# A change to a kernel

A Trainium2 kernel in Tile for eight cores. Each change is traced through the code before it is run; then its result is given, and at the end why.

## The inputs

From the reference program:

~~~python
kernel_name = 'mk_xattn_ffn_d1_seqx_r4_1576ee'
_drawn_inputs = setup_float32
def setup_float32(seed: int=0):
    np.random.seed(seed)
    _w = jnp.asarray
    def _rec_inputs():
        import jax
        import jax.numpy as jnp
        _rk = jax.random.key(0)
        x = 7.22e-05 + 1 * jax.random.normal(jax.random.fold_in(_rk, 1), (32, 128, 512), jnp.float32)
        _lenS = 128 - jax.random.randint(jax.random.fold_in(_rk, 7), (32,), 0, max(1, 128 // 4) + 1, jnp.int32)
        _lenS2 = 128 - jax.random.randint(jax.random.fold_in(_rk, 8), (32,), 0, max(1, 128 // 4) + 1, jnp.int32)
        _ctx_2048P = jax.random.normal(jax.random.fold_in(_rk, 11), (32, 16, 512), jnp.float32)
        _ctx_2048c = jax.random.dirichlet(jax.random.fold_in(_rk, 511), 0.3 * jnp.ones((16,), jnp.float32), (32, 128))
        _ctx_2048t = jnp.einsum('bsk,bkd->bsd', _ctx_2048c, _ctx_2048P)
        _ctx_2048t = _ctx_2048t * jax.lax.rsqrt(jnp.mean(jnp.square(_ctx_2048t)) + 1e-12) * 0.953939
        ctx_2048 = 4.13588e-05 + 0.999923 * (_ctx_2048t + 0.3 * jax.random.normal(jax.random.fold_in(_rk, 611), (32, 128, 512), jnp.float32))
        return (x, ctx_2048)
    x, ctx_2048 = _rec_inputs()
    def _L0_xattn_setup():
        import jax, jax.numpy as jnp
        import numpy as np
        N_HEAD = 8
        key = jax.random.key(0)
        k1, k2, k3 = jax.random.split(key, 3)
        b, d, m = (4, 256, 512)
        c, n = (256, 512)
        q = jax.random.normal(k1, (b, d, m), dtype=jnp.float32)
        k = jax.random.normal(k2, (d // d * b, d, n), dtype=jnp.float32).reshape(b, d, n)
        v = jax.random.normal(k3, (b, c, n), dtype=jnp.float32)
        return {'q': q, 'k': k, 'v': v}
    _L0_xattn_all = _L0_xattn_setup()
    _L0_xattn_in = {k: v for k, v in _L0_xattn_all.items() if k in ()}
    del _L0_xattn_all
    def _L0_ffn_setup():
        import jax, jax.numpy as jnp
        import numpy as np
        DIM = 512
        HIDDEN = 2048
        NUM_EXPERTS = 2
        BATCH, SEQ = (4, 256)
        key = jax.random.key(0)
        k1, k2, k3, k4 = jax.random.split(key, 4)
        x = jax.random.normal(k1, (BATCH, SEQ, DIM), dtype=jnp.float32)
        w_router = jax.random.normal(k2, (NUM_EXPERTS, DIM), dtype=jnp.float32) * (1.0 / np.sqrt(DIM))
        w_fc = jax.random.normal(k3, (NUM_EXPERTS, HIDDEN, DIM), dtype=jnp.float32) * (1.0 / np.sqrt(DIM))
        w_proj = jax.random.normal(k4, (NUM_EXPERTS, DIM, HIDDEN), dtype=jnp.float32) * (1.0 / np.sqrt(HIDDEN))
        return {'x': x, 'w_router': w_router, 'w_fc': w_fc, 'w_proj': w_proj}
    _L0_ffn_all = _L0_ffn_setup()
    _L0_ffn_in = {k: v for k, v in _L0_ffn_all.items() if k in ('w_router', 'w_fc', 'w_proj')}
    del _L0_ffn_all
    return {'x': x, 'ctx_2048': ctx_2048, 'L0_ffn_w_router': _L0_ffn_in['w_router'], 'L0_ffn_w_fc': _L0_ffn_in['w_fc'], 'L0_ffn_w_proj': _L0_ffn_in['w_proj']}
def setup_float32(seed=0):
    import zlib
    import numpy as np
    out = dict(_drawn_inputs(seed))
    spreads = {}
    factors = {}
    for name, (base, spread) in spreads.items():
        noise = np.random.default_rng([zlib.crc32(name.encode()), seed]).standard_normal(out[name].shape)
        drawn = base * np.exp(spread * noise) if base else spread * noise
        out[name] = jnp.asarray(drawn.astype(out[name].dtype))
    for name, factor in factors.items():
        out[name] = (out[name] * factor).astype(out[name].dtype)
    return out
def setup_inputs():
    return {k: jnp.asarray(v).astype(jnp.bfloat16) for k, v in setup_float32(0).items()}
~~~

## The kernel

This version passes the check below.

~~~python
from concourse import mybir
import concourse.bass as bass
BF = mybir.dt.bfloat16
F32 = mybir.dt.float32
I32 = mybir.dt.int32
A = mybir.AluOpType
AF = mybir.ActivationFunctionType
AX = mybir.AxisListType
GROUPS = [list(range(8))]
EPS = 1e-5
NB = 4
def input_shard_spec():
    h8 = ("core_a", "core_b", "hbm")
    return {
        "x": (h8, None, None),
        "ctx_2048": (h8, None, None),
        "L0_ffn_w_fc": (None, h8, None),
        "L0_ffn_w_proj": (None, None, h8),
    }
def kernel(tc, ins, outs):
    nc = tc.nc
    x, ctx = ins["x"], ins["ctx_2048"]
    wr, wfc, wpj = ins["L0_ffn_w_router"], ins["L0_ffn_w_fc"], ins["L0_ffn_w_proj"]
    out = outs[0]
    with (
        tc.sbuf_pool(name="const", bufs=1) as cp,
        tc.sbuf_pool(name="work", bufs=2) as wk,
        tc.sbuf_pool(name="epool", bufs=4) as ep,
        tc.psum_pool(name="ps_s", bufs=1) as ps_s,
        tc.psum_pool(name="ps_uz", bufs=1) as ps_uz,
        tc.psum_pool(name="ps_f", bufs=2) as ps_f,
    ):
        xn = cp.tile([128, NB, 512], BF, name="xn")
        cn = cp.tile([128, NB, 512], BF, name="cn")
        nc.sync.dma_start(out=cn[:, 0, :], in_=ctx[0])
        nc.scalar.dma_start(out=xn[:, 0, :], in_=x[0])
        nc.sync.dma_start(out=cn[:, 1:4, :], in_=ctx[1:4].rearrange("b s d -> s b d"))
        nc.scalar.dma_start(out=xn[:, 1:4, :], in_=x[1:4].rearrange("b s d -> s b d"))
        wfn = cp.tile([128, 2, 2, 512], BF, name="wfn")
        wpn = cp.tile([128, 2, 4, 256], BF, name="wpn")
        for e in range(2):
            nc.sync.dma_start(out=wfn[:, e], in_=wfc[e].rearrange("(a p) d -> p a d", p=128))
        for e in range(2):
            nc.sync.dma_start(out=wpn[:, e], in_=wpj[e].rearrange("(c p) h -> p c h", p=128))
        wrb = cp.tile([128, 2, 512], BF, name="wrb")
        nc.sync.dma_start(out=wrb[:], in_=wr[:, :].unsqueeze(0).broadcast_to([128, 2, 512]))
        ident = cp.tile([128, 128], BF, name="ident")
        nc.gpsimd.memset(ident[:], 1.0)
        nc.gpsimd.affine_select(out=ident[:], in_=ident[:], compare_op=A.is_equal, fill=0.0,
                                base=0, pattern=[[-1, 128]], channel_multiplier=1)
        pidx = cp.tile([128, 1], I32, name="pidx")
        nc.gpsimd.iota(pidx[:], pattern=[[0, 1]], base=0, channel_multiplier=1)
        pbit = cp.tile([128, 1], I32, name="pbit")
        nc.vector.tensor_scalar(pbit[:], pidx[:], 16, None, op0=A.bitwise_and)
        pbf = cp.tile([128, 1], F32, name="pbf")
        nc.vector.tensor_copy(pbf[:], pbit[:])
        mE = cp.tile([128, 1], F32, name="mE")
        mO = cp.tile([128, 1], F32, name="mO")
        nc.vector.tensor_scalar(mE[:], pbf[:], -1.0 / 16, 1.0, op0=A.mult, op1=A.add)
        nc.vector.tensor_scalar(mO[:], pbf[:], 1.0 / 16, None, op0=A.mult)
        mhalf = cp.tile([128, 1], F32, name="mhalf")
        nc.gpsimd.memset(mhalf[:], -0.5)
        vT = cp.tile([128, NB, 4, 8, 17], BF, name="vT")
        nc.gpsimd.memset(vT[:, :, :, :, 16:17], 1.0)
        tri = cp.tile([128, 128], BF, name="tri")
        nc.gpsimd.memset(tri[:], 1.0)
        nc.gpsimd.affine_select(out=tri[:], in_=tri[:], compare_op=A.is_ge, fill=0.0,
                                base=0, pattern=[[1, 128]], channel_multiplier=-1)
        ones = cp.tile([128, 128], BF, name="ones")
        nc.gpsimd.memset(ones[:], 1.0)
        colid = cp.tile([128, 128], F32, name="colid")
        nc.gpsimd.iota(colid[:], pattern=[[1, 128]], base=1, channel_multiplier=0, allow_small_or_imprecise_dtypes=True)
        tp1 = cp.tile([128, 1], F32, name="tp1")
        nc.vector.tensor_copy(tp1[:], pidx[:])
        tm = cp.tile([128, 1], F32, name="tm")
        nc.vector.tensor_scalar(tm[:], tp1[:], -1.0, 128.0, op0=A.mult, op1=A.add)
        nc.vector.tensor_scalar(tp1[:], tp1[:], 1.0, None, op0=A.add)
        zTs = [cp.tile([128, 4, 129], BF, name=f"zT{i}") for i in range(2)]
        for zt in zTs:
            nc.gpsimd.memset(zt[:, :, 0:1], 0.0)
        q = cp.tile([128, NB, 512], BF, name="q")
        kEO = cp.tile([128, NB, 2, 512], BF, name="kEO")
        def stats(src, tag):
            st = wk.tile([128, 6], F32, name="st" + tag)
            mv = wk.tile([128, 2], F32, name="mv" + tag)
            ve = wk.tile([128, 1], F32, name="ve" + tag)
            rs = wk.tile([128, 1], F32, name="rs" + tag)
            nc.vector.bn_stats(out=st[:], in_=src)
            nc.vector.bn_aggr(out=mv[:], in_=st[:])
            nc.vector.tensor_scalar(ve[:], mv[:, 1:2], EPS, None, op0=A.add)
            nc.gpsimd.tensor_tensor(rs[:], ve[:], mhalf[:], op=A.pow)
            return mv, rs
        def prep(b):
            mv, rs = stats(xn[:, b, :], "1")
            nc.vector.tensor_scalar(q[:, b, :], xn[:, b, :], mv[:, 0:1], rs[:, 0:1], op0=A.subtract, op1=A.mult)
            nc.vector.tensor_scalar(kEO[:, b, 0, :], cn[:, b, :], mE[:, 0:1], None, op0=A.mult)
            nc.vector.tensor_scalar(kEO[:, b, 1, :], cn[:, b, :], mO[:, 0:1], None, op0=A.mult)
            vt = ps_f.tile([128, 4, 8, 16], BF, name="vt", tag="f")
            for i in range(4):
                nc.tensor.transpose(vt[:, i].rearrange("p h c -> p (h c)"), cn[:, b, 128 * i:128 * i + 128], ident[:])
            nc.vector.tensor_copy(vT[:, b, :, :, 0:16].rearrange("p i h c -> p (i h) c"), vt[:].rearrange("p i h c -> p (i h) c"))
        wmine = cp.tile([128, 4, 1024], BF, name="wmine")
        wev = [cp.tile([128, 8, 1024], BF, name=f"wev{i}") for i in range(4)]
        def weights():
            k = 0
            for part in range(4):
                e = part % 2
                for half in range(2):
                    pt = ps_f.tile([128, 512], BF, name="wt", tag="f")
                    for s in range(4):
                        t = half * 4 + s
                        if part < 2:
                            dc, a = t // 2, t % 2
                            src = wfn[:, e, a, 128 * dc:128 * dc + 128]
                        else:
                            a, dc = t // 4, t % 4
                            src = wpn[:, e, dc, 128 * a:128 * a + 128]
                        nc.tensor.transpose(pt[:, 128 * s:128 * s + 128], src, ident[:])
                    nc.vector.tensor_copy(wmine[:, part, 512 * half:512 * half + 512], pt[:])
        def fcT(e, hid, dc):
            r, a = hid // 2, hid % 2
            return wev[e][:, r, dc * 256 + a * 128:dc * 256 + a * 128 + 128]
        def pjT(e, hid, dc):
            r, a = hid // 2, hid % 2
            return wev[2 + e][:, r, a * 512 + dc * 128:a * 512 + dc * 128 + 128]
        pvt = {}
        rT = {}
        def qk_exp(banks, which):
            n = len(banks)
            S = ps_s.tile([128, 3 if which == 0 else 2, 512], F32, name=f"S{which}")
            for k, (b, par, i, g) in enumerate(banks):
                nc.tensor.matmul(S[:, k, :], lhsT=kEO[32 * g:32 * g + 32, b, par, 128 * i:128 * i + 128],
                                 rhs=q[32 * g:32 * g + 32, b, :], start=True, stop=True)
            e = ep.tile([128, 3 if which == 0 else 2, 512], BF, name=f"e{which}")
            nc.scalar.activation(e[:, 0:n, :], S[:, 0:n, :], AF.Exp, scale=0.25)
            return e
        def pv(banks, e):
            for k, (b, par, i, g) in enumerate(banks):
                first, last = (i, g) == (0, 0), (i, g) == (3, 3)
                if first:
                    pvt[0] = ps_uz.tile([128, 4, 4, 17], F32, name="pv")
                acc = pvt[0]
                for mt in range(4):
                    nc.tensor.matmul(acc[:, mt, g, :], lhsT=e[:, k, 128 * mt:128 * mt + 128], rhs=vT[:, b, i, 2 * g + par, :],
                                     start=first and mt == 0, stop=last and mt == 3, skip_group_check=True)
                if last:
                    if par == 0:
                        rT[b] = wk.tile([128, 4, 4, 2, 16], BF, name="rT")
                    rz = wk.tile([128, 16], F32, name="rz")
                    nc.vector.reciprocal(rz[:].rearrange("p (m g) -> p m g", m=4), acc[:, :, :, 16])
                    nc.vector.tensor_tensor(rT[b][:, :, :, par, :].rearrange("p m g c -> p (m g) c"), acc[:, :, :, 0:16].rearrange("p m g c -> p (m g) c"),
                                            rz[:].unsqueeze(2).broadcast_to([128, 16, 16]), op=A.mult)
        wdc = cp.tile([128, 512], F32, name="wdc")
        def router_setup():
            nc.vector.tensor_tensor(wdc[:], wrb[:, 1, :], wrb[:, 0, :], op=A.subtract)
            sm = wk.tile([128, 1], F32, name="sm")
            nc.vector.reduce_sum(sm[:], wdc[:], axis=AX.X)
            nc.vector.tensor_scalar(sm[:], sm[:], 1.0 / 512, None, op0=A.mult)
            nc.vector.tensor_scalar(wdc[:], wdc[:], sm[:, 0:1], None, op0=A.subtract)
        def ffn(b):
            rp = ps_f.tile([128, 4, 128], BF, name="rp", tag="f")
            for mt in range(4):
                nc.tensor.transpose(rp[:, mt, :], rT[b][:, mt].rearrange("p g r c -> p (g r c)"), ident[:])
            x1 = wk.tile([128, 512], F32, name="x1")
            nc.vector.tensor_tensor(x1[:], rp[:].rearrange("p a b -> p (a b)"), xn[:, b, :], op=A.add)
            yield
            mv, rs = stats(x1[:], "2")
            z = wk.tile([128, 512], BF, name="z")
            nc.vector.tensor_scalar(z[:], x1[:], mv[:, 0:1], rs[:, 0:1], op0=A.subtract, op1=A.mult)
            junk = wk.tile([128, 512], F32, name="junk")
            d0 = wk.tile([128, 1], F32, name="d0")
            nc.vector.scalar_tensor_tensor(junk[:], x1[:], rs[:, 0:1], wdc[:], op0=A.mult, op1=A.mult, accum_out=d0[:])
            e1 = wk.tile([128, 1], F32, name="e1")
            nc.vector.tensor_scalar(e1[:], d0[:], 0.0, None, op0=A.is_gt)
            e1b = wk.tile([128, 1], BF, name="e1b")
            nc.vector.tensor_copy(e1b[:], e1[:])
            base = wk.tile([128, 1], F32, name="base")
            nc.vector.scalar_tensor_tensor(base[:], e1[:], tm[:, 0:1], tp1[:], op0=A.mult, op1=A.add)
            cs = ps_f.tile([128, 2], F32, name="cs", tag="f")
            nc.tensor.matmul(cs[:, 0:1], lhsT=tri[:], rhs=e1b[:], start=True, stop=True)
            nc.tensor.matmul(cs[:, 1:2], lhsT=ones[:], rhs=e1b[:], start=True, stop=True)
            nI = wk.tile([1, 2], I32, name="nI")
            nc.vector.tensor_scalar(nI[:, 0:1], cs[0:1, 1:2], -1.0, 129.0, op0=A.mult, op1=A.add)
            nc.vector.tensor_scalar(nI[:, 1:2], cs[0:1, 1:2], 1.0, None, op0=A.max)
            slot = wk.tile([128, 1], F32, name="slot")
            nc.vector.tensor_tensor(slot[:], base[:], cs[:, 0:1], op=A.subtract)
            P = wk.tile([128, 128], BF, name="P")
            nc.vector.tensor_scalar(P[:], colid[:], slot[:, 0:1], None, op0=A.is_equal)
            r0, r1 = nc.tensor.shape_register(4 + 2 * (b % 2)), nc.tensor.shape_register(5 + 2 * (b % 2))
            N0 = nc.tensor.value_load(nI[0:1, 0:1], min_val=1, max_val=129)
            N1 = nc.tensor.value_load(nI[0:1, 1:2], min_val=1, max_val=128)
            nc.tensor.move_shape([r0, r1], [[(1, N0)], [(-1, N1)]])
            zp = ps_f.tile([128, 4, 128], F32, name="zp", tag="f")
            for dc in range(4):
                nc.tensor.matmul(zp[:, dc, :], lhsT=z[:, 128 * dc:128 * dc + 128], rhs=P[:], start=True, stop=True)
            zT = zTs[b % 2]
            nc.vector.tensor_copy(zT[:, :, 1:129], zp[:])
            yield
            pp = ps_f.tile([128, 128], BF, name="pp", tag="f")
            nc.tensor.transpose(pp[:], P[:], ident[:])
            PT = wk.tile([128, 128], BF, name="PT")
            nc.vector.tensor_copy(PT[:], pp[:])
            nab = wk.tile([128, 1], F32, name="nab")
            nc.vector.tensor_scalar(nab[:], d0[:], -1.0, None, op0=A.mult)
            nc.vector.tensor_tensor(nab[:], nab[:], d0[:], op=A.min)
            pe = wk.tile([128, 1], F32, name="pe")
            nc.scalar.activation(pe[:], nab[:], AF.Exp)
            nc.vector.tensor_scalar(pe[:], pe[:], 1.0, None, op0=A.add)
            pw = wk.tile([128, 1], F32, name="pw")
            nc.vector.reciprocal(pw[:], pe[:])
            def dyn(ap):
                return [(1, ap[:, ::-1].shape_from_register(r1)), (0, ap.shape_from_register(r0))]
            aT = wk.tile([128, 16, 129], BF, name="aT")
            for h0 in range(0, 16, 3):
                nh = min(3, 16 - h0)
                h = ps_f.tile([128, 3, 129], F32, name="h", tag="f")
                for hh in range(nh):
                    for e, o in dyn(h[:, hh, :]):
                        for dc in range(4):
                            nc.tensor.matmul(o, lhsT=fcT(e, h0 + hh, dc), rhs=dyn(zT[:, dc, :])[1 - e][1], start=(dc == 0), stop=(dc == 3))
                hf = h[:, 0:nh, :].rearrange("p a b -> p (a b)")
                rl = wk.tile([128, 387], BF, name="rl")
                nc.scalar.activation(rl[:, 0:nh * 129], hf, AF.Relu, scale=0.5)
                lk = wk.tile([128, 387], BF, name="lk")
                nc.vector.scalar_tensor_tensor(lk[:, 0:nh * 129], hf, 0.5, rl[:, 0:nh * 129], op0=A.mult, op1=A.add)
                nc.vector.tensor_tensor(aT[:, h0:h0 + nh, :].rearrange("p a b -> p (a b)"), lk[:, 0:nh * 129], lk[:, 0:nh * 129], op=A.mult)
                yield
            yT = wk.tile([128, 4, 129], BF, name="yT")
            for dp in range(2):
                y = ps_f.tile([128, 2, 129], F32, name="y", tag="f")
                for dd in range(2):
                    for e, o in dyn(y[:, dd, :]):
                        for hid in range(16):
                            nc.tensor.matmul(o, lhsT=pjT(e, hid, 2 * dp + dd), rhs=dyn(aT[:, hid, :])[1 - e][1], start=(hid == 0), stop=(hid == 15))
                    yield
                nc.vector.tensor_copy(yT[:, 2 * dp:2 * dp + 2, :], y[:])
            ys = ps_f.tile([128, 4, 128], BF, name="ys", tag="f")
            for dc in range(4):
                nc.tensor.transpose(ys[:, dc, :], yT[:, dc, 1:129], ident[:])
            yb = wk.tile([128, 512], BF, name="yb")
            nc.vector.tensor_copy(yb[:], ys[:].rearrange("p a b -> p (a b)"))
            o = ps_f.tile([128, 512], F32, name="o", tag="f")
            nc.tensor.matmul(o[:], lhsT=PT[:], rhs=yb[:], start=True, stop=True)
            x2 = wk.tile([128, 512], BF, name="x2")
            nc.vector.scalar_tensor_tensor(x2[:], o[:], pw[:, 0:1], x1[:], op0=A.mult, op1=A.add)
            yield
            gath = wk.tile([128, 8, 512], BF, name="gath")
            with tc.collective(replica_groups=GROUPS, shared_outs=[gath[:]], sems=1) as cc:
                cc.remote_dma_broadcast_einops(gath[:], x2[:], remote_sem=cc.sems[0], repeat="R p f -> S p R f")
                cc.wait_inc(cc.sems[0], 16, acquire=[gath[:]])
            nc.sync.dma_start(out=out.rearrange("(r b) s d -> b s r d", b=NB)[b], in_=gath[:])
        prep(0)
        router_setup()
        gens = []
        def pump(n):
            for _ in range(n):
                if gens:
                    try:
                        next(gens[0])
                    except StopIteration:
                        gens.pop(0)
        seq = [(b, par, i, g) for b in range(NB) for par in range(2) for i in range(4) for g in range(4)]
        tiles = []
        p = 0
        while p < len(seq):
            n = min(3 if len(tiles) % 2 == 0 else 2, len(seq) - p)
            tiles.append(seq[p:p + n])
            p += n
        pend = []
        prepped = 0
        for t, banks in enumerate(tiles):
            e = qk_exp(banks, t % 2)
            pend.append((banks, e))
            if t == 0:
                weights()
                with tc.collective(replica_groups=GROUPS, shared_outs=[w[:] for w in wev], sems=4) as cc:
                    for w in range(4):
                        cc.remote_dma_broadcast_einops(wev[w][:], wmine[:, w, :], remote_sem=cc.sems[w], repeat="R p f -> S p R f")
                    for w in range(4):
                        cc.wait_inc(cc.sems[w], 16, acquire=[wev[w][:]])
            b, par, i, g = banks[-1]
            if prepped == b and (par, i) >= (1, 0) and b + 1 < NB:
                prep(b + 1)
                prepped = b + 1
            if len(pend) > 2:
                bk, ee = pend.pop(0)
                pv(bk, ee)
                if bk[-1][1:] == (1, 3, 3) or any(k[1:] == (1, 3, 3) for k in bk):
                    gens.append(ffn(bk[0][0]))
            pump(1)
        while pend:
            bk, ee = pend.pop(0)
            pv(bk, ee)
            if any(k[1:] == (1, 3, 3) for k in bk):
                gens.append(ffn(bk[0][0]))
            pump(1)
        while gens:
            pump(1)
~~~

## The check

Each version is built for the chip and then run in the instruction-level simulator with its race detector on. The run must end, and the outputs must be finite and agree with the reference within bounds. A version can fail by a data race, a semaphore race, a deadlock, NaN or inf, wrong values, a read of memory that it has not written, or a refusal by the build. The simulator fills memory that was never written with NaN and refuses most reads of bytes that still belong to an earlier tile. Tile gives a tile its slot at its first write; tiles of one tag take their slots in the order in which the code first writes them, while other ready work may be reordered; a deadlock over slots is found when the kernel is built.

## Change 1, to the kernel above

~~~diff
--- before.py
+++ after.py
@@ -9,6 +9,7 @@
 GROUPS = [list(range(8))]
 EPS = 1e-5
 NB = 4
+ET = mybir.EngineType
 def input_shard_spec():
     h8 = ("core_a", "core_b", "hbm")
     return {
@@ -24,7 +25,7 @@
     out = outs[0]
     with (
         tc.sbuf_pool(name="const", bufs=1) as cp,
-        tc.sbuf_pool(name="work", bufs=2) as wk,
+        tc.sbuf_pool(name="work", bufs=3) as wk,
         tc.sbuf_pool(name="epool", bufs=4) as ep,
         tc.psum_pool(name="ps_s", bufs=1) as ps_s,
         tc.psum_pool(name="ps_uz", bufs=1) as ps_uz,
@@ -32,17 +33,19 @@
     ):
         xn = cp.tile([128, NB, 512], BF, name="xn")
         cn = cp.tile([128, NB, 512], BF, name="cn")
-        nc.sync.dma_start(out=cn[:, 0, :], in_=ctx[0])
-        nc.scalar.dma_start(out=xn[:, 0, :], in_=x[0])
-        nc.sync.dma_start(out=cn[:, 1:4, :], in_=ctx[1:4].rearrange("b s d -> s b d"))
-        nc.scalar.dma_start(out=xn[:, 1:4, :], in_=x[1:4].rearrange("b s d -> s b d"))
+        nc.sync.dma_start(out=xn[:, 0, :], in_=x[0])
+        nc.scalar.dma_start(out=cn[:, 0, :], in_=ctx[0])
+        warm = cp.tile([128, 1], F32, name="warm")
+        nc.vector.memset(warm[:], 0.0)
+        wrb = cp.tile([128, 2, 512], BF, name="wrb")
         wfn = cp.tile([128, 2, 2, 512], BF, name="wfn")
         wpn = cp.tile([128, 2, 4, 256], BF, name="wpn")
         for e in range(2):
             nc.sync.dma_start(out=wfn[:, e], in_=wfc[e].rearrange("(a p) d -> p a d", p=128))
         for e in range(2):
             nc.sync.dma_start(out=wpn[:, e], in_=wpj[e].rearrange("(c p) h -> p c h", p=128))
-        wrb = cp.tile([128, 2, 512], BF, name="wrb")
+        nc.sync.dma_start(out=xn[:, 1:4, :], in_=x[1:4].rearrange("b s d -> s b d"))
+        nc.sync.dma_start(out=cn[:, 1:4, :], in_=ctx[1:4].rearrange("b s d -> s b d"))
         nc.sync.dma_start(out=wrb[:], in_=wr[:, :].unsqueeze(0).broadcast_to([128, 2, 512]))
         ident = cp.tile([128, 128], BF, name="ident")
         nc.gpsimd.memset(ident[:], 1.0)
@@ -78,6 +81,13 @@
         zTs = [cp.tile([128, 4, 129], BF, name=f"zT{i}") for i in range(2)]
         for zt in zTs:
             nc.gpsimd.memset(zt[:, :, 0:1], 0.0)
+        nc.scalar.activation(warm[:], warm[:], AF.Exp)
+        held = [0]
+        def falloc(shape, dt, name):
+            held[0] += 1
+            return ps_f.tile(shape, dt, name=name, tag="f")
+        def ffree():
+            held[0] -= 1
         q = cp.tile([128, NB, 512], BF, name="q")
         kEO = cp.tile([128, NB, 2, 512], BF, name="kEO")
         def stats(src, tag):
@@ -92,21 +102,25 @@
             return mv, rs
         def prep(b):
             mv, rs = stats(xn[:, b, :], "1")
-            nc.vector.tensor_scalar(q[:, b, :], xn[:, b, :], mv[:, 0:1], rs[:, 0:1], op0=A.subtract, op1=A.mult)
             nc.vector.tensor_scalar(kEO[:, b, 0, :], cn[:, b, :], mE[:, 0:1], None, op0=A.mult)
             nc.vector.tensor_scalar(kEO[:, b, 1, :], cn[:, b, :], mO[:, 0:1], None, op0=A.mult)
-            vt = ps_f.tile([128, 4, 8, 16], BF, name="vt", tag="f")
+            yield 0, 700, 1
+            nc.vector.tensor_scalar(q[:, b, :], xn[:, b, :], mv[:, 0:1], rs[:, 0:1], op0=A.subtract, op1=A.mult)
+            vt = falloc([128, 4, 8, 16], BF, "vt")
             for i in range(4):
                 nc.tensor.transpose(vt[:, i].rearrange("p h c -> p (h c)"), cn[:, b, 128 * i:128 * i + 128], ident[:])
+            yield 300, 300
             nc.vector.tensor_copy(vT[:, b, :, :, 0:16].rearrange("p i h c -> p (i h) c"), vt[:].rearrange("p i h c -> p (i h) c"))
+            ffree()
+            yield 0, 0
         wmine = cp.tile([128, 4, 1024], BF, name="wmine")
         wev = [cp.tile([128, 8, 1024], BF, name=f"wev{i}") for i in range(4)]
         def weights():
-            k = 0
             for part in range(4):
                 e = part % 2
                 for half in range(2):
-                    pt = ps_f.tile([128, 512], BF, name="wt", tag="f")
+                    yield 0, 0, 1
+                    pt = falloc([128, 512], BF, "wt")
                     for s in range(4):
                         t = half * 4 + s
                         if part < 2:
@@ -116,7 +130,22 @@
                             a, dc = t // 4, t % 4
                             src = wpn[:, e, dc, 128 * a:128 * a + 128]
                         nc.tensor.transpose(pt[:, 128 * s:128 * s + 128], src, ident[:])
+                    yield 300, 300
                     nc.vector.tensor_copy(wmine[:, part, 512 * half:512 * half + 512], pt[:])
+                    ffree()
+            with tc.collective(replica_groups=GROUPS, shared_outs=[w[:] for w in wev], sems=4) as cc:
+                for w in range(4):
+                    cc.remote_dma_broadcast_einops(wev[w][:], wmine[:, w, :], remote_sem=cc.sems[w], repeat="R p f -> S p R f")
+                for w in range(4):
+                    cc.wait_inc(cc.sems[w], 16, acquire=[wev[w][:]])
+            yield 0, 2000
+            nc.vector.tensor_tensor(wdc[:], wrb[:, 1, :], wrb[:, 0, :], op=A.subtract)
+            sm = wk.tile([128, 1], F32, name="sm")
+            nc.vector.reduce_sum(sm[:], wdc[:], axis=AX.X)
+            nc.vector.tensor_scalar(sm[:], sm[:], 1.0 / 512, None, op0=A.mult)
+            nc.vector.tensor_scalar(wdc[:], wdc[:], sm[:, 0:1], None, op0=A.subtract)
+            yield 0, 0
+        wdc = cp.tile([128, 512], F32, name="wdc")
         def fcT(e, hid, dc):
             r, a = hid // 2, hid % 2
             return wev[e][:, r, dc * 256 + a * 128:dc * 256 + a * 128 + 128]
@@ -150,115 +179,123 @@
                     nc.vector.reciprocal(rz[:].rearrange("p (m g) -> p m g", m=4), acc[:, :, :, 16])
                     nc.vector.tensor_tensor(rT[b][:, :, :, par, :].rearrange("p m g c -> p (m g) c"), acc[:, :, :, 0:16].rearrange("p m g c -> p (m g) c"),
                                             rz[:].unsqueeze(2).broadcast_to([128, 16, 16]), op=A.mult)
-        wdc = cp.tile([128, 512], F32, name="wdc")
-        def router_setup():
-            nc.vector.tensor_tensor(wdc[:], wrb[:, 1, :], wrb[:, 0, :], op=A.subtract)
-            sm = wk.tile([128, 1], F32, name="sm")
-            nc.vector.reduce_sum(sm[:], wdc[:], axis=AX.X)
-            nc.vector.tensor_scalar(sm[:], sm[:], 1.0 / 512, None, op0=A.mult)
-            nc.vector.tensor_scalar(wdc[:], wdc[:], sm[:, 0:1], None, op0=A.subtract)
+        gemm_done = set()
         def ffn(b):
-            rp = ps_f.tile([128, 4, 128], BF, name="rp", tag="f")
+            yield 0, 700, 1
+            rp = falloc([128, 4, 128], BF, "rp")
             for mt in range(4):
                 nc.tensor.transpose(rp[:, mt, :], rT[b][:, mt].rearrange("p g r c -> p (g r c)"), ident[:])
+            yield 300, 200
             x1 = wk.tile([128, 512], F32, name="x1")
             nc.vector.tensor_tensor(x1[:], rp[:].rearrange("p a b -> p (a b)"), xn[:, b, :], op=A.add)
-            yield
+            ffree()
+            junk = wk.tile([128, 512], BF, name="junk")
+            d0 = wk.tile([128, 1], F32, name="d0")
+            nc.vector.scalar_tensor_tensor(junk[:], x1[:], 1.0, wdc[:], op0=A.mult, op1=A.mult, accum_out=d0[:])
+            e1 = wk.tile([128, 1], BF, name="e1")
+            nc.vector.tensor_scalar(e1[:], d0[:], 0.0, None, op0=A.is_gt)
             mv, rs = stats(x1[:], "2")
-            z = wk.tile([128, 512], BF, name="z")
-            nc.vector.tensor_scalar(z[:], x1[:], mv[:, 0:1], rs[:, 0:1], op0=A.subtract, op1=A.mult)
-            junk = wk.tile([128, 512], F32, name="junk")
-            d0 = wk.tile([128, 1], F32, name="d0")
-            nc.vector.scalar_tensor_tensor(junk[:], x1[:], rs[:, 0:1], wdc[:], op0=A.mult, op1=A.mult, accum_out=d0[:])
-            e1 = wk.tile([128, 1], F32, name="e1")
-            nc.vector.tensor_scalar(e1[:], d0[:], 0.0, None, op0=A.is_gt)
-            e1b = wk.tile([128, 1], BF, name="e1b")
-            nc.vector.tensor_copy(e1b[:], e1[:])
             base = wk.tile([128, 1], F32, name="base")
             nc.vector.scalar_tensor_tensor(base[:], e1[:], tm[:, 0:1], tp1[:], op0=A.mult, op1=A.add)
-            cs = ps_f.tile([128, 2], F32, name="cs", tag="f")
-            nc.tensor.matmul(cs[:, 0:1], lhsT=tri[:], rhs=e1b[:], start=True, stop=True)
-            nc.tensor.matmul(cs[:, 1:2], lhsT=ones[:], rhs=e1b[:], start=True, stop=True)
+            yield 0, 1400, 1
+            cs = falloc([128, 2], F32, "cs")
+            nc.tensor.matmul(cs[:, 0:1], lhsT=tri[:], rhs=e1[:], start=True, stop=True)
+            nc.tensor.matmul(cs[:, 1:2], lhsT=ones[:], rhs=e1[:], start=True, stop=True)
             nI = wk.tile([1, 2], I32, name="nI")
-            nc.vector.tensor_scalar(nI[:, 0:1], cs[0:1, 1:2], -1.0, 129.0, op0=A.mult, op1=A.add)
-            nc.vector.tensor_scalar(nI[:, 1:2], cs[0:1, 1:2], 1.0, None, op0=A.max)
             slot = wk.tile([128, 1], F32, name="slot")
             nc.vector.tensor_tensor(slot[:], base[:], cs[:, 0:1], op=A.subtract)
             P = wk.tile([128, 128], BF, name="P")
             nc.vector.tensor_scalar(P[:], colid[:], slot[:, 0:1], None, op0=A.is_equal)
+            nc.vector.tensor_scalar(nI[:, 0:1], cs[0:1, 1:2], -1.0, 129.0, op0=A.mult, op1=A.add)
+            nc.vector.tensor_scalar(nI[:, 1:2], cs[0:1, 1:2], 1.0, None, op0=A.max)
+            ffree()
+            z = wk.tile([128, 512], BF, name="z")
+            nc.vector.tensor_scalar(z[:], x1[:], mv[:, 0:1], rs[:, 0:1], op0=A.subtract, op1=A.mult)
+            yield 70, 1200
+            while b >= 2 and b - 2 not in gemm_done:
+                yield 0, 200
+            yield 0, 0, 1
+            zp = falloc([128, 4, 128], F32, "zp")
+            for dc in range(4):
+                nc.tensor.matmul(zp[:, dc, :], lhsT=z[:, 128 * dc:128 * dc + 128], rhs=P[:], start=True, stop=True)
+            zT = zTs[b % 2]
+            nc.vector.tensor_copy(zT[:, :, 1:129], zp[:])
+            ffree()
             r0, r1 = nc.tensor.shape_register(4 + 2 * (b % 2)), nc.tensor.shape_register(5 + 2 * (b % 2))
             N0 = nc.tensor.value_load(nI[0:1, 0:1], min_val=1, max_val=129)
             N1 = nc.tensor.value_load(nI[0:1, 1:2], min_val=1, max_val=128)
             nc.tensor.move_shape([r0, r1], [[(1, N0)], [(-1, N1)]])
-            zp = ps_f.tile([128, 4, 128], F32, name="zp", tag="f")
-            for dc in range(4):
-                nc.tensor.matmul(zp[:, dc, :], lhsT=z[:, 128 * dc:128 * dc + 128], rhs=P[:], start=True, stop=True)
-            zT = zTs[b % 2]
-            nc.vector.tensor_copy(zT[:, :, 1:129], zp[:])
-            yield
-            pp = ps_f.tile([128, 128], BF, name="pp", tag="f")
-            nc.tensor.transpose(pp[:], P[:], ident[:])
-            PT = wk.tile([128, 128], BF, name="PT")
-            nc.vector.tensor_copy(PT[:], pp[:])
             nab = wk.tile([128, 1], F32, name="nab")
-            nc.vector.tensor_scalar(nab[:], d0[:], -1.0, None, op0=A.mult)
-            nc.vector.tensor_tensor(nab[:], nab[:], d0[:], op=A.min)
+            nc.vector.tensor_tensor(nab[:], d0[:], rs[:], op=A.mult)
+            ndb = wk.tile([128, 1], F32, name="ndb")
+            nc.vector.tensor_scalar(ndb[:], nab[:], -1.0, None, op0=A.mult)
+            nc.vector.tensor_tensor(nab[:], nab[:], ndb[:], op=A.min)
             pe = wk.tile([128, 1], F32, name="pe")
             nc.scalar.activation(pe[:], nab[:], AF.Exp)
-            nc.vector.tensor_scalar(pe[:], pe[:], 1.0, None, op0=A.add)
-            pw = wk.tile([128, 1], F32, name="pw")
-            nc.vector.reciprocal(pw[:], pe[:])
+            yield 300, 900
             def dyn(ap):
                 return [(1, ap[:, ::-1].shape_from_register(r1)), (0, ap.shape_from_register(r0))]
             aT = wk.tile([128, 16, 129], BF, name="aT")
             for h0 in range(0, 16, 3):
                 nh = min(3, 16 - h0)
-                h = ps_f.tile([128, 3, 129], F32, name="h", tag="f")
+                yield 0, 0, 1
+                h = falloc([128, 3, 129], F32, "h")
                 for hh in range(nh):
                     for e, o in dyn(h[:, hh, :]):
                         for dc in range(4):
                             nc.tensor.matmul(o, lhsT=fcT(e, h0 + hh, dc), rhs=dyn(zT[:, dc, :])[1 - e][1], start=(dc == 0), stop=(dc == 3))
+                    yield 270, 0
                 hf = h[:, 0:nh, :].rearrange("p a b -> p (a b)")
                 rl = wk.tile([128, 387], BF, name="rl")
                 nc.scalar.activation(rl[:, 0:nh * 129], hf, AF.Relu, scale=0.5)
                 lk = wk.tile([128, 387], BF, name="lk")
                 nc.vector.scalar_tensor_tensor(lk[:, 0:nh * 129], hf, 0.5, rl[:, 0:nh * 129], op0=A.mult, op1=A.add)
+                ffree()
                 nc.vector.tensor_tensor(aT[:, h0:h0 + nh, :].rearrange("p a b -> p (a b)"), lk[:, 0:nh * 129], lk[:, 0:nh * 129], op=A.mult)
-                yield
+            yield 0, 0, 1
+            pp = falloc([128, 128], BF, "pp")
+            nc.tensor.transpose(pp[:], P[:], ident[:])
+            yield 70, 1200
+            PT = wk.tile([128, 128], BF, name="PT")
+            nc.vector.tensor_copy(PT[:], pp[:])
+            ffree()
+            nc.vector.tensor_scalar(pe[:], pe[:], 1.0, None, op0=A.add)
+            pw = wk.tile([128, 1], F32, name="pw")
+            nc.vector.reciprocal(pw[:], pe[:])
             yT = wk.tile([128, 4, 129], BF, name="yT")
             for dp in range(2):
-                y = ps_f.tile([128, 2, 129], F32, name="y", tag="f")
+                yield 0, 0, 1
+                y = falloc([128, 2, 129], F32, "y")
                 for dd in range(2):
                     for e, o in dyn(y[:, dd, :]):
                         for hid in range(16):
                             nc.tensor.matmul(o, lhsT=pjT(e, hid, 2 * dp + dd), rhs=dyn(aT[:, hid, :])[1 - e][1], start=(hid == 0), stop=(hid == 15))
-                    yield
+                            if hid % 8 == 7:
+                                yield 270, 0
                 nc.vector.tensor_copy(yT[:, 2 * dp:2 * dp + 2, :], y[:])
-            ys = ps_f.tile([128, 4, 128], BF, name="ys", tag="f")
+                ffree()
+            gemm_done.add(b)
+            yield 0, 500, 1
+            ys = falloc([128, 4, 128], BF, "ys")
             for dc in range(4):
                 nc.tensor.transpose(ys[:, dc, :], yT[:, dc, 1:129], ident[:])
+            yield 300, 200
             yb = wk.tile([128, 512], BF, name="yb")
             nc.vector.tensor_copy(yb[:], ys[:].rearrange("p a b -> p (a b)"))
-            o = ps_f.tile([128, 512], F32, name="o", tag="f")
+            ffree()
+            yield 0, 500, 1
+            o = falloc([128, 512], F32, "o")
             nc.tensor.matmul(o[:], lhsT=PT[:], rhs=yb[:], start=True, stop=True)
+            yield 270, 200
             x2 = wk.tile([128, 512], BF, name="x2")
             nc.vector.scalar_tensor_tensor(x2[:], o[:], pw[:, 0:1], x1[:], op0=A.mult, op1=A.add)
-            yield
+            ffree()
             gath = wk.tile([128, 8, 512], BF, name="gath")
             with tc.collective(replica_groups=GROUPS, shared_outs=[gath[:]], sems=1) as cc:
                 cc.remote_dma_broadcast_einops(gath[:], x2[:], remote_sem=cc.sems[0], repeat="R p f -> S p R f")
                 cc.wait_inc(cc.sems[0], 16, acquire=[gath[:]])
             nc.sync.dma_start(out=out.rearrange("(r b) s d -> b s r d", b=NB)[b], in_=gath[:])
-        prep(0)
-        router_setup()
-        gens = []
-        def pump(n):
-            for _ in range(n):
-                if gens:
-                    try:
-                        next(gens[0])
-                    except StopIteration:
-                        gens.pop(0)
+            yield 0, 0
         seq = [(b, par, i, g) for b in range(NB) for par in range(2) for i in range(4) for g in range(4)]
         tiles = []
         p = 0
@@ -266,33 +303,59 @@
             n = min(3 if len(tiles) % 2 == 0 else 2, len(seq) - p)
             tiles.append(seq[p:p + n])
             p += n
-        pend = []
-        prepped = 0
-        for t, banks in enumerate(tiles):
-            e = qk_exp(banks, t % 2)
-            pend.append((banks, e))
-            if t == 0:
-                weights()
-                with tc.collective(replica_groups=GROUPS, shared_outs=[w[:] for w in wev], sems=4) as cc:
-                    for w in range(4):
-                        cc.remote_dma_broadcast_einops(wev[w][:], wmine[:, w, :], remote_sem=cc.sems[w], repeat="R p f -> S p R f")
-                    for w in range(4):
-                        cc.wait_inc(cc.sems[w], 16, acquire=[wev[w][:]])
-            b, par, i, g = banks[-1]
-            if prepped == b and (par, i) >= (1, 0) and b + 1 < NB:
-                prep(b + 1)
-                prepped = b + 1
-            if len(pend) > 2:
-                bk, ee = pend.pop(0)
-                pv(bk, ee)
-                if bk[-1][1:] == (1, 3, 3) or any(k[1:] == (1, 3, 3) for k in bk):
-                    gens.append(ffn(bk[0][0]))
-            pump(1)
-        while pend:
-            bk, ee = pend.pop(0)
-            pv(bk, ee)
-            if any(k[1:] == (1, 3, 3) for k in bk):
-                gens.append(ffn(bk[0][0]))
-            pump(1)
-        while gens:
-            pump(1)
+        gens = []
+        now = [0]
+        def start(g, prio):
+            gens.append([prio, 0, now[0], g])
+            return gens[-1]
+        def pump_one(limit=None):
+            ok = [g for g in gens if g[2] <= now[0] and (limit is None or g is limit) and (held[0] < 2 or not g[1])]
+            if not ok:
+                return False
+            g = min(ok, key=lambda r: (r[0], r[2]))
+            try:
+                g[1] = 0
+                cost, lat, *slot = next(g[3])
+                g[1] = len(slot)
+                now[0] += cost
+                g[2] = now[0] + lat
+            except StopIteration:
+                gens.remove(g)
+            return True
+        def finish(g):
+            while g in gens:
+                if not pump_one(g) and not pump_one():
+                    now[0] = min(r[2] for r in gens if r[2] > now[0])
+        def fill(until):
+            while now[0] < until and pump_one():
+                pass
+            now[0] = max(now[0], until)
+        with tc.manual_schedule(engines={ET.PE, ET.Activation, ET.DVE}):
+            finish(start(prep(0), 0))
+            start(weights(), 5)
+            es = {0: qk_exp(tiles[0], 0)}
+            prepped = 0
+            preps = {}
+            for t, banks in enumerate(tiles):
+                s0 = now[0]
+                b, par, i, g = tiles[min(t + 2, len(tiles) - 1)][-1]
+                if b + 1 < NB and b + 1 not in preps and (par, i) >= (0, 2):
+                    preps[b + 1] = start(prep(b + 1), 1)
+                if t + 1 < len(tiles):
+                    nb = tiles[t + 1][-1][0]
+                    if nb in preps:
+                        finish(preps[nb])
+                    es[t + 1] = qk_exp(tiles[t + 1], (t + 1) % 2)
+                    now[0] += 400
+                if t > 0:
+                    pv(tiles[t - 1], es.pop(t - 1))
+                    now[0] += 130 * len(tiles[t - 1])
+                    done = [k[0] for k in tiles[t - 1] if k[1:] == (1, 3, 3)]
+                    if done:
+                        start(ffn(done[0]), 2 + done[0])
+                fill(s0 + (1350 if len(banks) == 3 else 920))
+            pv(tiles[-1], es.pop(len(tiles) - 1))
+            start(ffn(NB - 1), 0)
+            while gens:
+                if not pump_one():
+                    now[0] = min(g[2] for g in gens if g[2] > now[0])
~~~

### Trace

1. Hunks in order.
   - `ET` is added and the work pool goes from 2 to 3 buffers.
   - Input DMAs are reordered, and a `warm` tile with an early Exp is added.
   - `falloc`/`ffree` count held `ps_f` slots (tag "f", 2 slots).
   - `prep`, `weights` and `ffn` become generators yielding (cost, latency, slot flag). `router_setup` moves to the end of `weights`.
   - In `ffn`, `d0` loses its `rs` factor, `junk` and `e1` become bf16, `nab` takes the factor instead, `pp` moves after the h loop, and `gemm_done` guards `zTs` and the shape registers.
   - The driver becomes a modelled clock under `tc.manual_schedule` for PE, ACT and DVE.

2. Space. Constants: `wev` 65536, `kEO` and `wmine` 8192 each, `xn`, `cn`, `wfn`, `wpn`, `q` 4096 each, `vT` 4352, `wrb`, `wdc`, `zTs` about 2 KiB each, the rest about 1.5 KiB. That is near 114.5 thousand bytes. `epool` is 4*(3072+2048) = 20480. One work set is `gath` 8192, `aT` 4128, `x1` 2048, `junk`, `z`, `yT`, `yb`, `x2`, `rT` about 1 KiB each, `rl`, `lk` 800 each, and about 1.3 KiB of small tiles: about 23.4 thousand, times 3 is 70 thousand. The sum is near 205 thousand, against roughly 208 KiB (212992) usable by the Trainium skill's SBUF page. It fits by more than 7 KiB. PSUM stays 3+2+1+2 = 8 banks.

3. Does every `falloc` come from a step gated by `held[0] < 2`? `vt` follows `yield 0, 700, 1`; `wt`, `zp`, `h`, `pp`, `y` follow `yield 0, 0, 1`; `rp`, `cs`, `ys`, `o` follow a flagged yield too. The `while b >= 2` wait is followed by its own flagged yield. No generator holds a tile at a flagged yield: `ffree()` runs before each. A third tile is therefore written only after the reads of some earlier one are issued, and slots come from a free pool, so engine order forms no cycle here. A holder is always runnable, so the `min(...)` over later times always has an entry.

4. Is `wev`, and `wdc`, written before `ffn(0)` reads it, given that `weights` has priority 5 and `ffn(0)` priority 2? Running the clock from 0 after `prep(0)`:
   - t=0: qk to 400, wt0 to 700, ready 1000; the clock jumps to 1350.
   - t=1: `tiles[3]` is banks 8,9 with i=2, so `prep(1)` starts. 1350+400+390 = 2140; its first step costs 0, then copy0 and wt1, to 2440.
   - t=2: 3100; `vt` to 3400 (held 2), copy1 frees, wt2 to 3700, `vt` copy.
   - t=3 to t=7: one part each, wt3 to wt7, ending at 9760.
   - t=8: copy7 and the collective at 10420, ready 12420.
   - t=10: 12030+660 = 12690, so `wdc` is written.
   
   Bank 31 lies in tile 12 (30,31,32), so `ffn(0)` starts at t=13. Both writers are traced before any reader.

5. `prep` against its users: `finish(preps[nb])` runs before `qk_exp(tiles[t + 1], ...)`, so `kEO`, `q` and the `vT` copy of batch `nb` precede both matmul kinds. A tile mixing two batches uses its last bank's batch, and the earlier one was finished already. The `xn`/`cn` reads wait on DMAs issued in the setup.

6. Work slots: can DVE stall for ever on a fourth generation? `x1` lives until `x2`. `ffn(3)` writes `x1` before its `gemm_done` wait, with priority 0, and needs `x1(0)` released. The release must precede it in DVE order.
   - There are 51 tiles (25 pairs, then 3 banks). `ffn(1)` starts at t=26 (bank 63 in tile 25), `ffn(2)` at t=39 (bank 95 in tile 38), `ffn(3)` after t=50.
   - `ffn(0)` runs the head over about t=13 to 20 because of latencies 700, 1400, 1200 and 900. Slack is 690 on a 3-bank tile and 130 on a 2-bank tile; with steps of 270 that gives 3+1 steps a pair. Sixteen h steps end near t=28, `pp` and its 1200 near t=30, sixteen y steps near t=38, the tail near t=42.
   - `prep(2)` and `prep(3)` cost about a step each. `ffn(1)` and `ffn(2)` rank lower.
   
   So `ffn(0)` has issued `x2` some eight tiles before `ffn(3)` begins. The most live at once is 0,1,2 and then 1,2,3: three buffers. `rT(3)` needs only the `rp` of `ffn(0)`, at about t=14. This is the closest margin in the change, and it holds.

7. Shared `zTs[b % 2]` and registers 4 to 7: `gemm_done.add(b)` follows the last y matmul, and `while b >= 2 and b - 2 not in gemm_done` precedes both the `zT` copy and `move_shape`. PE order then keeps batch 0's matmuls ahead of batch 2's registers. Batch 1 uses registers 6 and 7. The wait yields latency 200, so the clock advances and the others run.

8. Other slots: `S0` for tile 2 is written at t=1 after the exp of tile 0 was issued. `e0` and `e1` have 4 buffers with at most 2 pending each. `pv` is reopened at bank (0,0) only after `rz` and the multiply of the previous group are issued.

9. Accumulation with yields in the middle: `if hid % 8 == 7: yield 270, 0` splits a group. Other generators then write other "f" tiles, each with its own bank, and the tile loop's `qk_exp` and `pv` write the `S` or `pv` banks. The PSUM page says a `first_mm` clears only its own bank, so the partial sum survives. The e=1 group of `y` is complete before the e=0 group starts.

10. Arithmetic. `d0` is now x1·wdc without `rs`; `rs` is positive, so `is_gt` gives the same sign. `nab` = min(d0·rs, −d0·rs), the old value. `e1` holds 0 or 1, exact in bf16; `tm` and `tp1` remain fp32 scalar and tensor. `accum_out=d0[:]` is still F32 although `junk` is bf16, and `junk` is never read. `nI` is written before `value_load`. `P` and `pe` outlive the h loop in their own slots, three generations deep.

11. Pool engine: `rs` by pow is not pinned, and DVE waits for it. A `wait_inc` depends only on peers running the same program up to work issued earlier, so no cycle appears. Which engine carries the wait is not printed. `warm` is set by memset before the Exp reads it.

12. Weighing: no fault was found. The riskiest access is the write of `x1` by `ffn(3)` into the slot of `ffn(0)`; `start(ffn(NB - 1), 0)` comes after the tile loop, in which `ffn(0)` finishes near t=42. Remaining doubt lies in the builder's treatment of `manual_schedule` and the bf16 `junk` beside an accumulator. The forecast is that the version passes.

Verdict before the run: it passes the check (chance of passing: 82 in 100).

### Result

The version passed the check.

## Why change 1 passed

A near version deadlocked:

~~~text
concourse.bass_interp.DeadlockException: Deadlock detected!
Tile x1_1405 (needed by I-1406, InstTensorTensor from kernel.py::189) is waiting for a slot of tag 'x1' (without tag= or offset=, a tile's tag is its name) of pool 'work' (bufs=2); all of that tag's slots are held by x1_1348, x1_561.
Tile cs_1422 (needed by I-1423, InstMatmult from kernel.py::201) is waiting for a slot of tag 'f' of pool 'ps_f' (bufs=2); all of that tag's slots are held by o_1403, rp_1385.
If the tiles on a line above must be live at the same time, raise bufs= for their tag or give some of them another tag.
[cut]
~~~

From that version to this one:

~~~diff
--- before.py
+++ after.py
@@ -26,5 +26,5 @@
     with (
         tc.sbuf_pool(name="const", bufs=1) as cp,
-        tc.sbuf_pool(name="work", bufs=2) as wk,
+        tc.sbuf_pool(name="work", bufs=3) as wk,
         tc.sbuf_pool(name="epool", bufs=4) as ep,
         tc.psum_pool(name="ps_s", bufs=1) as ps_s,
@@ -180,4 +180,5 @@
                     nc.vector.tensor_tensor(rT[b][:, :, :, par, :].rearrange("p m g c -> p (m g) c"), acc[:, :, :, 0:16].rearrange("p m g c -> p (m g) c"),
                                             rz[:].unsqueeze(2).broadcast_to([128, 16, 16]), op=A.mult)
+        gemm_done = set()
         def ffn(b):
             yield 0, 700, 1
@@ -211,5 +212,8 @@
             z = wk.tile([128, 512], BF, name="z")
             nc.vector.tensor_scalar(z[:], x1[:], mv[:, 0:1], rs[:, 0:1], op0=A.subtract, op1=A.mult)
-            yield 70, 1200, 1
+            yield 70, 1200
+            while b >= 2 and b - 2 not in gemm_done:
+                yield 0, 200
+            yield 0, 0, 1
             zp = falloc([128, 4, 128], F32, "zp")
             for dc in range(4):
@@ -271,4 +275,5 @@
                 nc.vector.tensor_copy(yT[:, 2 * dp:2 * dp + 2, :], y[:])
                 ffree()
+            gemm_done.add(b)
             yield 0, 500, 1
             ys = falloc([128, 4, 128], BF, "ys")
~~~

The likeliest break was the `work` pool's `x1` tag. `x1` is written at the head of `ffn` and last read by `x2` at its tail. Under `manual_schedule`, DVE keeps traced order, so an `x1` write waiting for a slot holds every DVE instruction traced after it, including the read that would free the slot. `tc.sbuf_pool(name="work", bufs=3)` keeps this right.

The near version has `bufs=2`, and its message shows the cycle. `x1_1405` waits while `x1_1348` and `x1_561` hold both slots; by the order of the ids these are likely batches 2, 1 and 0. I-1406, the write of `x1_1405`, also reads `rp_1385`, so `rp` stays held. `o_1403` is held because its reader, the `x2` instruction, was likely traced behind I-1406. That same `x2` would release `x1_561`. `cs_1422` waits on the two `f` slots as a consequence.

Counting tiles and instructions from `x1` to `base` gives 1405 to 1421, so `cs` is the next tile and no `x2` was traced between.

With three buffers, batch 2 takes a third slot and DVE goes on to `x2`. Batch 3 needs batch 0's slot, and `start(ffn(NB - 1), 0)` stands after the tile loop. The rule comes from the code and the message.

On a chip. No chip run of this version is shown, and a pass in the simulator leaves that open.

The trace in hindsight. Step 6 decided it: `x1` lives until `x2`, DVE order must put the release first, and three generations are live at once. Recounted: 51 tiles; `ffn(0)`, `ffn(1)` and `ffn(2)` start at t=13, 26 and 39; slack is 690 and 130. Its "near t=42" end is an estimate, but it agrees with the near run, where `o_1403` likely belongs to batch 0 while batch 2 writes `x1`.

The trace put the risk at `ffn(3)`, which is the right place with three buffers; with two the cycle already closes at batch 2.

The result settles the doubts about `manual_schedule` and the bf16 `junk`. Step 11 left the engine of the wait open: `wait_inc` executes nothing here, and later accesses of the acquired buffers wait.

To carry over. When software-pipelined generators are interleaved on an engine whose order is fixed, count how many generations of the longest-lived tile are open at each first write, and check that the read that frees a slot is traced before the write that needs it.
